# A change to a kernel

A Trainium2 kernel in raw Bass. Each change is traced through the code before it is run; then its result is given, and at the end why.

## The inputs

The reference program's inputs, by name, type and shape:

~~~text
x: float32 [16, 512, 256]
adj: float32 [512, 512]
L0_gnn_Wq: float32 [256, 256]
L0_gnn_Wk: float32 [256, 256]
L0_gnn_Wv: float32 [256, 256]
L1_gnn_weight: float32 [256, 256]
L1_gnn_bias: float32 [256]
L2_gnn_w3_w: float32 [256, 512]
L2_gnn_w3_b: float32 [256]
L2_gnn_u3_w: float32 [256, 256]
L2_gnn_u3_b: float32 [256]
L2_gnn_w4_w: float32 [256, 512]
L2_gnn_w4_b: float32 [256]
L2_gnn_w5_w: float32 [256, 512]
L2_gnn_w5_b: float32 [256]
L2_gnn_u5_w: float32 [256, 256]
L2_gnn_u5_b: float32 [256]
L3_gnn_Wq: float32 [256, 256]
L3_gnn_bq: float32 [256]
L3_gnn_Wk: float32 [256, 256]
L3_gnn_bk: float32 [256]
L3_gnn_Wv: float32 [256, 256]
L3_gnn_bv: float32 [256]
L3_gnn_Wo: float32 [256, 256]
L3_gnn_bo: float32 [256]
~~~

## The kernel

This version passes the check below. Parts that the changes do not touch are left out, as marked.

~~~python
import numpy as np
from contextlib import ExitStack
import concourse.bass as bass
from concourse import mybir
F32 = mybir.dt.float32
F32R = mybir.dt.float32r
ALU = mybir.AluOpType
ACT = mybir.ActivationFunctionType
AX = mybir.AxisListType
P = 128
LANES = 2
STEPS = 3
HEADS = 8
EPS = 1e-5
NEG = 1.0e9
def gnn_stack(nc, x, adj, wq0, wk0, wv0, w1, b1, w3, bw3, u3, bu3, w4, bw4, w5, bw5, u5, bu5,
              wq, bq, wk, bk, wv, bv, wo, bo, out):
    B, N, D = x.shape
    NT = N // P
    DT = D // P
    ITERS = B // LANES
    HD = D // HEADS
    PAIRS = HEADS // 2
    HEADJOBS = LANES * HEADS
    QT = NT * HEADJOBS
    UNIT = 2 * DT * N
    LT = (NT - 1) * HEADJOBS
    RING = 3 * NT
# ... lines 29 to 31 left out
    with ExitStack() as ctx:
        def sb(name, shape, dt=F32):
            return ctx.enter_context(nc.sbuf_tensor(name, shape, dt))
        def sem(name):
            return ctx.enter_context(nc.semaphore(name))
        def sems(name, n=LANES):
            return [sem(f"{name}{k}") for k in range(n)]
# ... lines 39 to 42 left out
        W = {n: sb(f"W_{n}", [P, 2, DT, D], F32R) for n in wnames}
# ... lines 44 to 47 left out
        crow = sb("crow", [P, D])
# ... lines 49 to 56 left out
        xn = sb("xn", [P, LANES, NT, D])
# ... lines 58 to 68 left out
        ra = sb("ra", [P, 11 * UNIT - N], F32R)
        pt_whole = sb("pt_whole", [P, N])
        def fview(word, a, b):
            return fa[:, word:word + a * b].rearrange("p (a b) -> p a b", a=a)
        def rview(unit, a, b, units=1):
            return ra[:, unit * UNIT:(unit + units) * UNIT].rearrange("p (s a b) -> p s a b", a=a, b=b)
        def f32(v):
            return v.bitcast(F32)
        H, L = 0, 1
        XNS = [rview(0, NT, D), rview(1, NT, D)]
        HTS = [rview(2, DT, N), rview(3, DT, N)]
        AB = [rview(4, DT, N), rview(5, DT, N)]
        RELH = [ra[:, (2 + l) * UNIT:(3 + l) * UNIT].rearrange("p (a b) -> p a b", a=NT) for l in range(2)]
        RELL = [ra[:, (4 + l) * UNIT:(5 + l) * UNIT].rearrange("p (a b) -> p a b", a=NT) for l in range(2)]
        STK = rview(0, 2, N, units=2)
        SRC = [rview(2, 4, N, units=2), rview(4, 4, N, units=2)]
        VP = ra[:, 6 * UNIT:8 * UNIT].rearrange("p (a e c) -> p a e c", e=2, c=P)
        X3T = rview(8, DT, N)
        PT = ra[:, 9 * UNIT:].rearrange("p (s b) -> p s b", b=N)
        REL = [fview(0, NT, N), fview(NT * N, NT, N)]
        XS = [fview(0, NT, D), fview(NT * N, NT, D)]
        hT = [fview(0, DT, N), fview(DT * N, DT, N)]
        tr, tz, thv = [fview((2 + k) * DT * N, DT, N) for k in range(3)]
        SC = fview(0, RING, N)
        XIN = [fview(2 * NT * N + l * NT * D, NT, D) for l in range(LANES)]
        assert (HEADJOBS - 2) % 3 == 2
        ps = ctx.enter_context(nc.psum_tensor("ps", [P, 8, N], F32))
        def pair(b):
            return ps[:, b:b + 2, :]
        Y = (6, 4)
        QK = ((2, 3, 4, 5), (4, 5, 6, 7))
        def natural(b):
            return ps[:, b:b + 2, :].rearrange("p b (t d) -> p (b t) d", d=D)
        adj_in = sem("adj_loaded"); w0_in = sem("layer_0_weights_loaded"); w2_in = sem("layer_2_weights_loaded")
        w3_in = sem("other_weights_loaded"); c_dve = sem("dve_chain")
        VIA_PSUM = ["g0", "wv0", "w4", "wd", "w5", "u3", "u5"]
        WT_BANK = [4, 5, 6, 7, 0, 1, 2]
        DIRECT = ["w1", "wk", "wv", "wo", "wq"]
        s_act = sem("setup_act"); s_dve = sem("setup_dve"); s_pe = sem("setup_pe"); s_pool = sem("setup_pool")
        NW, ND = len(VIA_PSUM), len(DIRECT)
# ... lines 109 to 120 left out
        u_ps = sems("u_ps"); u_h = sems("u_h"); u_l = sems("u_l"); o_ps = sems("o_ps")
        ln_v = sems("ln_var"); ln_r = sems("ln_rstd")
        x1s_f = sems("x1_scaled"); x1_r = sems("x1_ready"); x1s_h = sems("x1s_h"); x1s_l = sems("x1s_l"); xb_r = sems("x1_plus_bias")
        t_ps = sems("t_ps"); t_h = sems("t_h"); t_l = sems("t_l"); o1_ps = sems("o1_ps")
        x2_r = sems("x2_ready")
# ... lines 126 to 134 left out
        vv_ps = sems("v_ps"); vv_h = sems("v_h"); vv_l = sems("v_l")
# ... lines 136 to 142 left out
        CHAIN = 48 + 8
        W3_LOADS = 4 + 8 + 7 + 2
        gates = {"dve": sem("dve_gate"), "pool": sem("pool_gate"), "sp": sem("sp_gate")}
        def settle(eng, who):
            eng.sem_inc(gates[who], 1)
# ... lines 148 to 156 left out
        def _(sp):
            def rows(ap):
                return ap.rearrange("(t p) d -> p t d", p=P)
            sp.dma_start(adj_n[:, :, :], rows(adj)).then_inc(adj_in, 16)
            for group, loads in ((w0_in, ((stk0, wk0), (stq0, wq0), (stv0, wv0))),
                                 (w2_in, ((st4, w4), (st3, w3), (st5, w5), (stu3, u3), (stu5, u5))),
                                 (w3_in, ((stq, wq), (st1, w1), (stkk, wk), (stvv, wv)))):
                for dst, src in loads:
                    sp.dma_start(dst, rows(src)).then_inc(group, 16)
            wo_rows = wo.rearrange("(j e p) d -> e p j d", e=2, p=HD)
            bv_rows = bv.rearrange("(j e p) -> e p j", e=2, p=HD)
# ... lines 168 to 180 left out
            with sp.Fori(0, ITERS) as it:
                for n in range(HEADJOBS):
# ... lines 183 to 192 left out
                    if n == HEADS + 5:
                        sp.wait_ge(x4_r[0], it + 1)
                        settle(sp, "sp")
                        sp.dma_start(ov[0][it], xn[:, 0, :, :]).then_inc(out_done[0], 16)
                sp.wait_ge(x4_r[1], it + 1)
                settle(sp, "sp")
                sp.dma_start(ov[1][it], xn[:, 1, :, :]).then_inc(out_done[1], 16)
            for l in range(LANES):
                sp.wait_ge(out_done[l], 16 * (ITERS + 1))
        @block.gpsimd
        def _(gp):
            nc.gpsimd.memset(ident[:, :], 0.0).then_inc(s_pool, 1)
            nc.gpsimd.memset(mhalf[:, 0:4], -0.5).then_inc(s_pool, 1)
            nc.gpsimd.memset(mhalf[:, 4:8], -1.0).then_inc(s_pool, 1)
            nc.gpsimd.memset(ones1[:, :], 1.0).then_inc(s_pool, 1)
            gp.wait_ge(s_pool, consts + 4)
            nc.gpsimd.affine_select(out=ident[:, :], in_=ident[:, :], compare_op=ALU.not_equal, fill=1.0,
                                    base=0, pattern=[[-1, P]], channel_multiplier=1).then_inc(s_pool, 1)
            gp.wait_ge(s_dve, deg + 1)
            nc.gpsimd.tensor_tensor(dtmp[:, 2, :], dtmp[:, 1, :], mhalf[:, 0:NT], ALU.pow).then_inc(s_pool, 1)
            def load_x(l, i, k):
                settle(gp, "pool")
                gp.dma_start(XIN[l], xv[l][i]).then_inc(x_in[l], 16)
            def split_x(l, k):
                gp.wait_ge(x_in[l], 16 * k + 16)
                settle(gp, "pool")
                nc.gpsimd.tensor_scalar(XNS[l][:, H], XIN[l], 1.0, 1.0, ALU.mult, ALU.mult).then_inc(xs_h[l], 1)
                gp.wait_ge(xs_h[l], k + 1)
                nc.gpsimd.tensor_tensor(XNS[l][:, L], XIN[l], f32(XNS[l][:, H]), ALU.subtract).then_inc(xs_l[l], 1)
            gp.wait_ge(s_pe, wt_ps + 2)
            for l in range(LANES):
                load_x(l, 0, 0)
            for l in range(LANES):
                split_x(l, 0)
            gp.wait_ge(w3_in, 16 * W3_LOADS)
            nc.gpsimd.tensor_scalar(stq, stq, float(HD) ** -0.5, 1.0, ALU.mult, ALU.mult).then_inc(s_pool, 1)
            for k, name in enumerate(DIRECT):
                gp.wait_ge(s_act, wd_h + k + 1)
                nc.gpsimd.tensor_tensor((Wo if name == "wo" else W[name])[:, L], direct[name],
                                        f32((Wo if name == "wo" else W[name])[:, H]), ALU.subtract).then_inc(s_pool, 1)
            gp.wait_ge(s_pool, wd_l + ND)
            gp.wait_ge(s_pe, crow_ps + 1)
            nc.gpsimd.tensor_scalar(mask[:, :, :], adj_n[:, :, :], -1.0, NEG, ALU.add, ALU.mult).then_inc(s_pool, 1)
            nc.gpsimd.memset(f32(ra[:, 6 * UNIT:8 * UNIT]), 0.0).then_inc(s_pool, 1)
            gp.wait_ge(s_dve, biases + 1)
            with gp.Fori(0, ITERS) as it:
                def rstd_of(l, k):
                    gp.wait_ge(ln_v[l], it * 4 + (k + 1))
                    nc.gpsimd.tensor_tensor(rstd[:, l, :], veps[:, l, :], mhalf[:, 0:NT],
                                            ALU.pow).then_inc(ln_r[l], 1)
                def squares(l):
                    gp.wait_ge(sq_f[l], it + 1)
                    for t in range(1, NT):
                        nc.gpsimd.tensor_tensor(REL[l][:, 0], REL[l][:, 0], REL[l][:, t],
                                                ALU.add).then_inc(sq_s[l], 1)
                        if t < NT - 1:
                            gp.wait_ge(sq_s[l], it * (NT - 1) + t)
                def rnorm_of(l):
                    gp.wait_ge(ssq_c[l], it + 1)
                    nc.gpsimd.tensor_tensor(rnorm[:, l, :], ssq[:, l, :], mhalf[:, 0:NT],
                                            ALU.pow).then_inc(rn_r[l], 1)
                def add_row(l, row, signal):
                    for t in range(NT):
                        ins = nc.gpsimd.tensor_tensor(xn[:, l, t], xn[:, l, t], row[:, :], ALU.add)
                    ins.then_inc(signal[l], 1)
                squares(0)
                rnorm_of(0)
                squares(1)
                rstd_of(0, 0)
                rnorm_of(1)
                gp.wait_ge(x1_r[0], it + 1)
                add_row(0, b1row, xb_r)
                rstd_of(1, 0)
                gp.wait_ge(x1_r[1], it + 1)
                add_row(1, b1row, xb_r)
                rstd_of(0, 1)
                rstd_of(1, 1)
                rstd_of(0, 2)
                rstd_of(1, 2)
                for l in range(LANES):
                    gp.wait_ge(x3_ps[l], it + 1)
                    add_row(l, crow, xc_r)
                for n in range(HEADJOBS):
                    for c in range(0, NT, 2):
                        gp.wait_ge(ex, it * QT + (n * NT + c + 2))
                        s0 = (n % 3) * NT + c
                        nc.gpsimd.tensor_tensor(rsum[:, s0:s0 + 2], esum[:, s0:s0 + 2], mhalf[:, 4:6],
                                                ALU.pow).then_inc(rs_r, 1)
                        gp.wait_ge(rs_r, it * (QT // 2) + ((n * NT + c) // 2 + 1))
                        settle(gp, "pool")
                        for t in range(2):
                            nc.gpsimd.tensor_scalar(SC[:, s0 + t], SC[:, s0 + t], rsum[:, s0 + t:s0 + t + 1], 1.0,
                                                    ALU.mult, ALU.mult).then_inc(nrm, 1)
                    if n == HEADS + 3:
                        rstd_of(0, 3)
                gp.wait_ge(pt_ps, it * QT + (QT - NT))
                for l in range(LANES):
                    load_x(l, (it + 1) % ITERS, it + 1)
                gp.wait_ge(sc_ps, it * QT + QT)
                for l in range(LANES):
                    split_x(l, it + 1)
                rstd_of(1, 3)
        @block.scalar
        def _(act):
            def copy(dst, src):
                return nc.scalar.copy(dst, src)
            def xT_hi(l, k):
                act.wait_ge(xT_ps[l], k + 1)
                copy(HTS[l][:, H], pair(4 * l)).then_inc(xT_h[l], 1)
            def y_hi(l, k):
                act.wait_ge(y_ps[l], k + 1)
                copy(AB[l][:, H], pair(Y[l])).then_inc(y_h[l], 1)
            for t in range(NT):
                act.wait_ge(s_pe, adjT_ps + t + 1)
# ... lines 307 to 315 left out
            for name in DIRECT:
                if name == "wq":
                    act.wait_ge(s_pool, wq_s + 1)
                copy((Wo if name == "wo" else W[name])[:, H], direct[name]).then_inc(s_act, 1)
            for l in range(LANES):
                y_hi(l, 0)
            act.wait_ge(s_dve, biases + 1)
            act.sem_inc(z_t, 1)
            act.sem_inc(v_t, 1)
            with act.Fori(0, ITERS) as it:
                v = it + 1
                def hi(dst, src, ready, signal, value=None):
                    act.wait_ge(ready, v if value is None else value)
                    copy(dst, src).then_inc(signal, 1)
                def rel_hi(l):
                    for c in range(2):
                        t = slice(2 * c, 2 * c + 2)
                        hi(RELH[l][:, t], REL[l][:, t], rel_f[l], rel_h[l], it * 2 + (c + 1))
                def square(l):
                    act.wait_ge(rel_l[l], v)
                    nc.scalar.activation(REL[l][:, :, :], REL[l][:, :, :], ACT.Square).then_inc(sq_f[l], 1)
                rel_hi(0)
                square(0)
                rel_hi(1)
                hi(AB[0][:, H], pair(0), u_ps[0], u_h[0], it * 2 + 2)
                square(1)
                hi(AB[1][:, H], pair(4), u_ps[1], u_h[1], it * 2 + 2)
                hi(XNS[0][:, H], XS[0], x1s_f[0], x1s_h[0])
                hi(AB[0][:, H], pair(0), t_ps[0], t_h[0])
                hi(XNS[1][:, H], XS[1], x1s_f[1], x1s_h[1])
                hi(AB[1][:, H], pair(4), t_ps[1], t_h[1])
                hi(XNS[0][:, H], xn[:, 0], x2_r[0], xn_h[0])
                hi(HTS[0][:, H], pair(0), hT_ps[0], hT_h[0])
                for j in range(STEPS):
                    for l in range(LANES):
                        m = it * 6 + (j * 2 + l + 1)
                        o = 1 - l
# ... lines 353 to 377 left out
                def qk_hi(l, i):
                    d, k = i // 2, i % 2
                    act.wait_ge(qk_ps[l], it * 4 + (i + 1))
                    nc.scalar.activation(SRC[l][:, d, 2 * k], ps[:, QK[l][i]], ACT.Identity,
                                         bias=cols[:, (BQ, BK)[k], d:d + 1]).then_inc(qk_h[l], 1)
                def v_hi(l, b):
                    act.wait_ge(s_pool, vp_zero + 1)
                    act.wait_ge(vv_ps[l], v)
                    src = natural(b).rearrange("p t (j e c) -> p (t j) e c", e=2, c=HD)
                    copy(VP[:, :, 0, 0:HD], src[:, :, 0])
                    copy(VP[:, :, 1, 2 * HD:3 * HD], src[:, :, 1]).then_inc(vv_h[l], 1)
                for i in range(4):
                    qk_hi(0, i)
                for n in range(-2, HEADJOBS + 1):
                    def prob_hi(q):
                        if 0 <= n < HEADJOBS:
                            if n > 0:
                                act.wait_ge(pv, it * QT + ((n - 1) * NT + q + 1))
                            hi(PT[:, 2 * q + H] if q < NT - 1 else pt_whole[:, :], ps[:, 4 + q], pt_ps, pt_h, it * QT + (n * NT + q + 1))
                    def exponentials(q):
                        if n + 2 < HEADJOBS:
                            g = ((n + 2) * NT + q) % RING
                            act.wait_ge(ttr, it * QT + ((n + 2) * NT + q + 1 + 2))
                            nc.scalar.activation(SC[:, g], SC[:, g], ACT.Exp, bias=nmax[:, g:g + 1], scale=-1.0,
                                                 accum_out=esum[:, g:g + 1]).then_inc(ex, 1)
                    prob_hi(0)
                    prob_hi(1)
                    exponentials(0)
                    if n == -1:
                        hi(X3T[:, H], pair(6), x3_ps[1], x3_h[1])
                    prob_hi(2)
                    exponentials(1)
                    if n == -2:
                        v_hi(0, 2)
                    exponentials(2)
                    exponentials(3)
                    prob_hi(3)
                    if n == -1:
                        for i in range(4):
                            qk_hi(1, i)
                    if n == HEADS:
                        v_hi(1, 0)
                for l in range(LANES):
# ... lines 421 to 424 left out
        def _(dve):
            TT, STT, TS = nc.vector.tensor_tensor, nc.vector.scalar_tensor_tensor, nc.vector.tensor_scalar
            steps = [0]
            def prep(ins):
                steps[0] += 1
                ins.then_inc(c_dve, 1)
            def settled():
                dve.wait_ge(c_dve, steps[0])
            def xT_lo(l, k):
                dve.wait_ge(xT_h[l], k + 1)
                TT(HTS[l][:, L], pair(4 * l), f32(HTS[l][:, H]), ALU.subtract).then_inc(xT_l[l], 1)
            def y_lo(l, k):
                dve.wait_ge(y_h[l], k + 1)
                TT(AB[l][:, L], pair(Y[l]), f32(AB[l][:, H]), ALU.subtract).then_inc(y_l[l], 1)
            dve.wait_ge(adj_in, 16)
            prep(nc.vector.reduce_sum(dtmp[:, 0, :], adj_n[:, :, :], AX.X))
            settled()
            TS(dtmp[:, 1, :], dtmp[:, 0, :], 1.2e-38, None, ALU.max).then_inc(s_dve, 1)
            for t in range(NT):
                dve.wait_ge(s_act, adjT_h + t + 1)
# ... lines 445 to 450 left out
            TT(st3[:, :, 0:D], st3[:, :, 0:D], st4[:, :, 0:D], ALU.subtract).then_inc(s_dve, 1)
            TT(st5[:, :, 0:D], st5[:, :, 0:D], st5[:, :, D:2 * D], ALU.add).then_inc(s_dve, 1)
            TS(stu5, stu5, 0.5, None, ALU.mult).then_inc(s_dve, 1)
            dve.wait_ge(s_pool, deg_r + 1)
            prep(TS(dtmp[:, 0, :], dtmp[:, 0, :], 0.0, None, ALU.is_gt))
# ... lines 456 to 461 left out
            dve.wait_ge(s_act, lo_sum + 1)
            TS(inexact[:, 1:2], inexact[:, 0:1], 0.0, None, ALU.not_equal).then_inc(s_dve, 1)
            for l in range(LANES):
                xT_lo(l, 0)
# ... lines 466 to 475 left out
            settled()
            TS(bvb[:, :, :], bvb[:, :, :], 0.5, None, ALU.mult).then_inc(s_dve, 1)
            prep(TS(cols[:, BZ, :], cols[:, BZ, :], 0.5, None, ALU.mult))
            prep(TS(cols[:, BR, :], cols[:, BR, :], 0.5, None, ALU.mult))
            settled()
            y_lo(0, 0)
            dve.wait_ge(s_pe, crow_ps + 1)
            TT(crow[:, :], crow[:, :], ps[:, 3, 0:D], ALU.add).then_inc(s_dve, 1)
            y_lo(1, 0)
            for _ in range(2):
                dve.sem_inc(ttr, 1)
            with dve.Fori(0, ITERS) as it:
                v = it + 1
                done = [0]
                def link(ins):
                    done[0] += 1
                    ins.then_inc(c_dve, 1)
                    dve.wait_ge(c_dve, it * CHAIN + (steps[0] + done[0]))
                def lo(dst, src, hi, wait_sem, value, signal):
                    dve.wait_ge(wait_sem, value)
                    TT(dst, src, f32(hi), ALU.subtract).then_inc(signal, 1)
                def statistics(l):
                    for t in range(NT):
                        ins = nc.vector.bn_stats(stats[:, l, t, :], xn[:, l, t, :])
                    link(ins)
                    settle(dve, "dve")
                    for t in range(NT):
                        ins = nc.vector.bn_aggr(mv[:, l, t, :], stats[:, l, t, :])
                    link(ins)
                    TS(veps[:, l, :], mv[:, l, :, 1], EPS, None, ALU.add).then_inc(ln_v[l], 1)
                def normalize(l, k, signal):
                    dve.wait_ge(ln_r[l], it * 4 + (k + 1))
                    if k == 0:
                        link(TT(rsd[:, l, :], rstd[:, l, :], dinv[:, :], ALU.mult))
                        for t in range(NT):
                            ins = TS(XS[l][:, t], xn[:, l, t], mv[:, l, t, 0:1], rsd[:, l, t:t + 1],
                                     ALU.subtract, ALU.mult)
                        ins.then_inc(x1s_f[l], 1)
                    for t in range(NT):
                        ins = TS(xn[:, l, t], xn[:, l, t], mv[:, l, t, 0:1], rstd[:, l, t:t + 1],
                                 ALU.subtract, ALU.mult)
                    ins.then_inc(signal[l], 1)
                def residual(l, b, scale, x):
                    for t in range(NT):
                        ins = STT(xn[:, l, t], natural(b)[:, t], scale[:, t:t + 1], x[:, t],
                                  ALU.mult, ALU.add)
                    link(ins)
                def rel_of(l):
                    dve.wait_ge(s_ps[l], v)
                    for c in range(2):
                        t = slice(2 * c, 2 * c + 2)
                        TT(REL[l][:, t], pair(4 * l + 2 * c), adj_n[:, t], ALU.mult).then_inc(rel_f[l], 1)
                    for c in range(2):
                        t = slice(2 * c, 2 * c + 2)
                        dve.wait_ge(rel_h[l], it * 2 + (c + 1))
                        ins = TT(RELL[l][:, t], REL[l][:, t], f32(RELH[l][:, t]), ALU.subtract)
                    ins.then_inc(rel_l[l], 1)
                def after_layer_0(l):
                    dve.wait_ge(ssq_ps[l], v)
                    nc.vector.tensor_copy(ssq[:, l, :], ps[:, 4 * l, 0:NT]).then_inc(ssq_c[l], 1)
                    dve.wait_ge(rn_r[l], v)
                    dve.wait_ge(o_ps[l], v)
                    dve.wait_ge(out_done[l], it * 16 + 16)
                    dve.wait_ge(s_pool, wd_l + ND)
                    residual(l, 4 * l + 2, rnorm[:, l], XIN[l])
                    statistics(l)
                def after_layer_1(l):
                    dve.wait_ge(o1_ps[l], v)
                    dve.wait_ge(xb_r[l], v)
                    residual(l, 4 * l + 2, dinv, xn[:, l])
                    statistics(l)
                    normalize(l, 1, x2_r)
                def enter_layer_2(l, b):
                    dve.wait_ge(hT_h[l], it * 3 + 1)
                    nc.vector.tensor_copy(hT[l], pair(b)).then_inc(h_f[l], 1)
                    TT(HTS[l][:, L], pair(b), f32(HTS[l][:, H]), ALU.subtract).then_inc(hT_l[l], 1)
                rel_of(0)
                rel_of(1)
                lo(AB[0][:, L], pair(0), AB[0][:, H], u_h[0], v, u_l[0])
                after_layer_0(0)
                lo(AB[1][:, L], pair(4), AB[1][:, H], u_h[1], v, u_l[1])
                normalize(0, 0, x1_r)
                lo(XNS[0][:, L], XS[0], XNS[0][:, H], x1s_h[0], v, x1s_l[0])
                after_layer_0(1)
                lo(AB[0][:, L], pair(0), AB[0][:, H], t_h[0], v, t_l[0])
                normalize(1, 0, x1_r)
                lo(XNS[1][:, L], XS[1], XNS[1][:, H], x1s_h[1], v, x1s_l[1])
                after_layer_1(0)
                lo(AB[1][:, L], pair(4), AB[1][:, H], t_h[1], v, t_l[1])
                lo(XNS[0][:, L], xn[:, 0], XNS[0][:, H], xn_h[0], it * 3 + 1, xn_l[0])
                enter_layer_2(0, 0)
                after_layer_1(1)
                def after_layer_2(l, count):
                    dve.wait_ge(tp_ps[l], count)
                    link(TT(xn[:, l], natural(6), xn[:, l], ALU.add))
                    statistics(l)
                def qk_lo(l, i):
                    d, k = i // 2, i % 2
                    dve.wait_ge(qk_h[l], it * 4 + (i + 1))
                    STT(SRC[l][:, d, 2 * k + L], ps[:, QK[l][i]], cols[:, (BQ, BK)[k], d:d + 1],
                        f32(SRC[l][:, d, 2 * k]), ALU.add, ALU.subtract).then_inc(qk_l[l], 1)
                for j in range(STEPS):
                    for l in range(LANES):
                        m = it * 6 + (j * 2 + l + 1)
                        o = 1 - l
                        last = l == 1 and j == STEPS - 1
                        lo(AB[0][:, L], pair(0), AB[0][:, H], a_h, m, a_l)
                        if j + l > 0 and not last:
                            lo(HTS[o][:, L], hT[o], HTS[o][:, H], hT_h[o], it * 3 + (j + 1 + l), hT_l[o])
                            lo(XNS[o][:, L], natural(6), XNS[o][:, H], xn_h[o], it * 3 + (j + 1 + l), xn_l[o])
                        if last:
                            after_layer_2(0, it * 3 + 3)
                        dve.wait_ge(r_t, m)
                        link(STT(tr, tr, 1.0, hT[l], ALU.add, ALU.mult))
                        link(nc.vector.tensor_copy(AB[1][:, H], tr))
                        TT(AB[1][:, L], tr, f32(AB[1][:, H]), ALU.subtract).then_inc(rh_l, 1)
                        if l == 0 and j == 0:
                            lo(XNS[1][:, L], xn[:, 1], XNS[1][:, H], xn_h[1], it * 3 + 1, xn_l[1])
# ... lines 594 to 601 left out
                        if last:
                            qk_lo(0, 0)
                            qk_lo(0, 1)
                        STT(hT[l], tz, 0.5, hT[l], ALU.mult, ALU.add).then_inc(h_f[l], 1)
                def v_lo(l, b):
                    dve.wait_ge(vv_h[l], v)
                    src = natural(b).rearrange("p t (j e c) -> p (t j) e c", e=2, c=HD)
                    TT(VP[:, :, 0, HD:2 * HD], src[:, :, 0], f32(VP[:, :, 0, 0:HD]), ALU.subtract)
                    TT(VP[:, :, 1, 3 * HD:4 * HD], src[:, :, 1], f32(VP[:, :, 1, 2 * HD:3 * HD]),
                       ALU.subtract).then_inc(vv_l[l], 1)
                def after_layer_3(l):
                    dve.wait_ge(yo_ps[l], v)
                    dve.wait_ge(xc_r[l], v)
                    TT(xn[:, l], natural(2), xn[:, l], ALU.add).then_inc(yo_r[l], 1)
                qk_lo(0, 2)
                qk_lo(0, 3)
                dve.wait_ge(s_pool, mask_r + 1)
                for n in range(-2, HEADJOBS + 1):
                    def masked(q):
                        if n + 2 < HEADJOBS:
                            g = ((n + 2) * NT + q) % RING
                            dve.wait_ge(sc_ps, it * QT + ((n + 2) * NT + q + 1))
                            if n >= 1 and q == 0:
                                dve.wait_ge(pt_ps, it * QT + n * NT)
                            settle(dve, "dve")
                            nc.vector.tensor_tensor_reduce(
                                out=SC[:, g], in0=ps[:, ((n + 2) * NT + q) % 2], in1=mask[:, q], scale=-1.0,
                                scalar=3.0e38, op0=ALU.add, op1=ALU.min, accum_out=nmax[:, g:g + 1]
                            ).then_inc(ttr, 1)
                    def prob_lo(q):
                        if 0 <= n < HEADJOBS:
                            lo(PT[:, 2 * q + L], ps[:, 4 + q], PT[:, 2 * q + H], pt_h, it * QT + (n * NT + q + 1), pt_l)
# ... lines 634 to 650 left out
                    if n >= 2 and n % 2 == 0:
# ... lines 652 to 654 left out
                        dve.wait_ge(pv, it * QT + n * NT)
                        link(nc.vector.tensor_copy(dst[:, tile, k + H], src))
                        TT(dst[:, tile, k + L], src, f32(dst[:, tile, k + H]), ALU.subtract).then_inc(ot_l, 1)
                    if n == HEADS:
                        v_lo(1, 0)
                        after_layer_3(0)
                    if n == HEADS + 1:
                        dve.wait_ge(yo_r[0], v)
                        statistics(0)
                    if n == HEADS + 2:
                        normalize(0, 3, x4_r)
                for l in range(LANES):
                    xT_lo(l, it + 1)
                after_layer_3(1)
                dve.wait_ge(yo_r[1], v)
                statistics(1)
# ... lines 671 to 675 left out
        def _(pe):
            mm = nc.tensor.matmul
            def mm3(dst, w_h, w_l, m_h, m_l, first, last, again=False):
                mm(dst, w_h, m_h, start=first, stop=False, skip_group_check=again)
                mm(dst, w_l, m_h, start=False, stop=False, skip_group_check=again)
                return mm(dst, w_h, m_l, start=False, stop=last, skip_group_check=again)
            def through(b, w, src, first=True, last=True, again=False):
                for o in range(DT):
                    c = slice(o * P, (o + 1) * P)
                    for d in range(DT):
                        ins = mm3(ps[:, b + o, :], w[:, H, d, c], w[:, L, d, c], src[:, H, d], src[:, L, d],
                                  first and d == 0, last and d == DT - 1, again)
                return ins
            def gather(b, xs, mh, ml, o):
                c = slice(o * P, (o + 1) * P)
                for t in range(NT):
                    ins = mm3(ps[:, b + o, :], xs[:, H, t, c], xs[:, L, t, c], mh[:, t], ml[:, t],
                              t == 0, t == NT - 1)
                return ins
            def gather_adj(b, xs):
                for o in range(DT):
                    mm(ps[:, b + o, :], xs[:, H, 0, o * P:(o + 1) * P], adjT[:, H, 0], start=True, stop=False)
                with pe.If(lo_words > 0):
                    for o in range(DT):
                        for t in range(NT):
                            mm(ps[:, b + o, :], xs[:, H, t, o * P:(o + 1) * P], adjT[:, L, t],
                               start=False, stop=False)
                for o in range(DT):
                    c = slice(o * P, (o + 1) * P)
                    for t in range(1, NT):
                        mm(ps[:, b + o, :], xs[:, H, t, c], adjT[:, H, t], start=False, stop=False)
                    for t in range(NT):
                        ins = mm(ps[:, b + o, :], xs[:, L, t, c], adjT[:, H, t], start=False, stop=t == NT - 1)
                return ins
            def to_natural(b, src, w):
                dst = natural(b)
                for t in range(NT):
                    c = slice(t * P, (t + 1) * P)
                    for d in range(DT):
                        ins = mm3(dst[:, t], src[:, H, d, c], src[:, L, d, c], w[:, H, d], w[:, L, d],
                                  d == 0, d == DT - 1)
                return ins
            def transpose_nodes(b, src):
                for d in range(DT):
                    for t in range(NT):
                        ins = nc.tensor.transpose(ps[:, b + d, t * P:(t + 1) * P], src[:, t, d * P:(d + 1) * P],
                                                  ident[:, :])
                return ins
            def transpose_features(b, src):
                dst = natural(b)
                for t in range(NT):
                    for d in range(DT):
                        ins = nc.tensor.transpose(dst[:, t, d * P:(d + 1) * P], src[:, d, t * P:(t + 1) * P],
                                                  ident[:, :])
                return ins
# ... lines 731 to 753 left out
            def x_transposed(l, k):
                pe.wait_ge(x_in[l], 16 * k + 16)
                transpose_nodes(4 * l, XIN[l]).then_inc(xT_ps[l], 1)
            def y_of(l, k):
                pe.wait_ge(xT_l[l], k + 1)
                through(Y[l], W["g0"], HTS[l]).then_inc(y_ps[l], 1)
# ... lines 760 to 773 left out
            with pe.Fori(0, ITERS) as it:
                v = it + 1
                def gram(l):
                    pe.wait_ge(y_l[l], v)
                    for t in range(NT):
                        c = slice(t * P, (t + 1) * P)
                        for d in range(DT):
                            ins = mm3(ps[:, 4 * l + t, :], HTS[l][:, H, d, c], HTS[l][:, L, d, c],
                                      AB[l][:, H, d], AB[l][:, L, d], d == 0, d == DT - 1)
                    ins.then_inc(s_ps[l], 1)
                def u_of(l, o):
                    if o == 0:
                        pe.wait_ge(rel_l[l], v)
                        pe.wait_ge(xs_l[l], v)
                    gather(4 * l, XNS[l], RELH[l], RELL[l], o).then_inc(u_ps[l], 1)
                def out_0(l):
                    pe.wait_ge(u_l[l], v)
                    pe.wait_ge(sq_s[l], it * (NT - 1) + (NT - 1))
                    for t in range(NT):
                        ins = mm(ps[:, 4 * l, t:t + 1], REL[l][:, 0, t * P:(t + 1) * P], ones1[:, :],
                                 start=True, stop=True)
                    ins.then_inc(ssq_ps[l], 1)
                    to_natural(4 * l + 2, AB[l], W["wv0"]).then_inc(o_ps[l], 1)
                def t_of(l):
                    pe.wait_ge(x1s_l[l], v)
                    gather_adj(4 * l, XNS[l]).then_inc(t_ps[l], 1)
                def out_1(l):
                    pe.wait_ge(s_pool, wd_l + ND)
                    pe.wait_ge(t_l[l], v)
                    to_natural(4 * l + 2, AB[l], W["w1"]).then_inc(o1_ps[l], 1)
                def h_transposed(l, b):
                    pe.wait_ge(x2_r[l], v)
                    transpose_nodes(b, xn[:, l]).then_inc(hT_ps[l], 1)
                gram(0)
                gram(1)
# ... lines 809 to 811 left out
                out_0(0)
                u_of(1, 1)
                out_0(1)
                t_of(0)
                out_1(0)
                t_of(1)
                h_transposed(0, 0)
                out_1(1)
                def x3_transposed(l, b):
                    pe.wait_ge(x3_r[l], v)
                    transpose_nodes(b, xn[:, l]).then_inc(x3_ps[l], 1)
                for j in range(STEPS):
                    for l in range(LANES):
                        m = it * 6 + (j * 2 + l + 1)
                        o = 1 - l
                        pe.wait_ge(xn_l[l], it * 3 + (j + 1))
                        if l == 0 and j == 0:
                            pe.wait_ge(hT_l[0], it * 3 + 1)
                        gather_adj(0, XNS[l]).then_inc(a_ps, 1)
                        pe.wait_ge(hT_l[l], it * 3 + (j + 1))
                        pe.wait_ge(z_t, m)
# ... lines 833 to 836 left out
                        pe.wait_ge(a_l, m)
                        through(2, W["w4"], AB[0], first=False).then_inc(r_ps, 1)
                        pe.wait_ge(v_t, m)
                        through(4, W["w5"], AB[0], last=False)
                        if l == 0 and j == 0:
                            h_transposed(1, 6)
                        pe.wait_ge(r_t, m)
                        through(2, W["wd"], AB[0], first=False, again=True).then_inc(z_ps, 1)
                        if l == 1 and j == STEPS - 1:
                            x3_transposed(0, 0)
                        pe.wait_ge(rh_l, m)
                        through(4, W["u5"], AB[1], first=False).then_inc(v_ps, 1)
                def qk_of(l, i):
                    w = W[("wq", "wk")[i % 2]]
                    c = slice(i // 2 * P, (i // 2 + 1) * P)
                    for d in range(DT):
                        ins = mm3(ps[:, QK[l][i], :], w[:, H, d, c], w[:, L, d, c], X3T[:, H, d], X3T[:, L, d],
                                  d == 0, d == DT - 1)
                    ins.then_inc(qk_ps[l], 1)
                pe.wait_ge(x3_l[0], v)
                pe.wait_ge(z_t, it * 6 + 7)
                qk_of(0, 0)
                qk_of(0, 1)
                pe.wait_ge(v_t, it * 6 + 7)
                qk_of(0, 2)
                qk_of(0, 3)
                pe.wait_ge(h_f[1], it * 4 + 4)
                transpose_features(6, hT[1]).then_inc(tp_ps[1], 1)
                pe.wait_ge(qk_l[0], it * 4 + 2)
                to_natural(2, X3T, W["wv"]).then_inc(vv_ps[0], 1)
                for n in range(-2, HEADJOBS + 1):
                    if 0 <= n < HEADJOBS:
                        pe.wait_ge(nrm, it * QT + (n + 1) * NT)
                    s = n - 1
                    pr = s // 2
                    if n >= 1:
# ... lines 873 to 881 left out
                    for k in range(NT):
# ... lines 883 to 886 left out
                        if n == 0:
                            pe.wait_ge(qk_l[1], it * 4 + (k + 1))
                        if 0 <= n < HEADJOBS:
                            for q in range(NT):
# ... lines 891 to 894 left out
                        if n >= 1:
                            w = VP[:, k * PAIRS + pr % PAIRS, s % 2, :]
                            dst = ps[:, 2 + pr % 2, :]
                            if k < NT - 1:
                                mm(dst, w, PT[:, 2 * k + H], start=s % 2 == 0 and k == 0, stop=False)
                                mm(dst, w, PT[:, 2 * k + L], start=False, stop=False).then_inc(pv, 1)
                            else:
                                mm(dst, f32(w), pt_whole[:, :], start=False, stop=s % 2 == 1).then_inc(pv, 1)
                        if n + 2 < HEADJOBS:
                            g = (n + 2) * NT + k
                            if k == 0:
                                slot = (n + 2) % 4
                                pe.wait_ge(stk[slot], it * (64 * HEADJOBS // 4) + 64 * ((n + 2) // 4 + 1))
                            pe.wait_ge(ttr, it * QT + (g + 1))
                            mm(ps[:, g % 2, :], STK[:, slot, 0, k * P:(k + 1) * P], STK[:, slot, 1, :],
                               start=True, stop=True).then_inc(sc_ps, 1)
                    if n == -2:
                        x3_transposed(1, 6)
                    if n == -1:
                        pe.wait_ge(x3_l[1], v)
                        for i in range(4):
                            qk_of(1, i)
                    if n == HEADS:
                        pe.wait_ge(ttr, it * QT + ((n + 3) * NT + 2))
                        to_natural(0, X3T, W["wv"]).then_inc(vv_ps[1], 1)
                    if n == HEADJOBS:
                        pe.wait_ge(ttr, it * QT + (QT + 2))
# ... lines 922 to 936 left out
_INS = ["x", "adj", "L0_gnn_Wq", "L0_gnn_Wk", "L0_gnn_Wv", "L1_gnn_weight", "L1_gnn_bias",
# ... lines 938 to 940 left out
def kernel(**inputs):
# ... lines 942 to 945 left out
    for name in _INS:
        a = np.ascontiguousarray(inputs[name])
        arrays[f"in_{name}"] = a
        args.append(nc.dram_tensor(f"in_{name}", a.shape, mybir.dt.from_np(a.dtype), kind="ExternalInput").ap())
    shape = tuple(inputs["x"].shape)
    args.append(nc.dram_tensor("out_0", shape, F32, kind="ExternalOutput").ap())
# ... lines 952 to 955 left out
~~~

## The check

Each version is built for the chip and then run in the instruction-level simulator with its race detector on. The run must end, and the outputs must be finite and agree with the reference within bounds. A version can fail by a data race, a semaphore race, a deadlock, NaN or inf, wrong values, a read of memory that it has not written, or a refusal by the build. The simulator fills memory that was never written with NaN and refuses most reads of bytes that still belong to an earlier tile. The race detector takes semaphore waits and drains, with what follows from them, as order. Queue order serves between TensorE's matmuls and transposes, except in the row-tile case below; on another engine it does not order a compute instruction's write after an earlier compute instruction's read, whatever the distance. It also counts as data races, when nothing orders them, two engines on one PSUM bank and 32-partition quadrant, reads included; two matmuls from different row tiles of one tiling mode into one bank and quadrant; and two Pool instructions in which different Q7 cores both read or both write the same 16 partitions, the cores being counted from each operand's start partition. A wait on an engine's compute instruction covers its earlier compute instructions. Most reads of SBUF or PSUM bytes last written under another tensor's name are refused, padding included.

## Change 1, to the kernel above

~~~diff
--- before.py
+++ after.py
@@ -78,6 +78,7 @@
         XNS = [rview(0, NT, D), rview(1, NT, D)]
         HTS = [rview(2, DT, N), rview(3, DT, N)]
         AB = [rview(4, DT, N), rview(5, DT, N)]
+        UB = [rview(8, DT, N), rview(9, DT, N)]
         RELH = [ra[:, (2 + l) * UNIT:(3 + l) * UNIT].rearrange("p (a b) -> p a b", a=NT) for l in range(2)]
         RELL = [ra[:, (4 + l) * UNIT:(5 + l) * UNIT].rearrange("p (a b) -> p a b", a=NT) for l in range(2)]
         STK = rview(0, 2, N, units=2)
@@ -268,10 +269,9 @@
                 rstd_of(0, 1)
                 rstd_of(1, 1)
                 rstd_of(0, 2)
+                gp.wait_ge(x3_ps[0], it + 1)
+                add_row(0, crow, xc_r)
                 rstd_of(1, 2)
-                for l in range(LANES):
-                    gp.wait_ge(x3_ps[l], it + 1)
-                    add_row(l, crow, xc_r)
                 for n in range(HEADJOBS):
                     for c in range(0, NT, 2):
                         gp.wait_ge(ex, it * QT + (n * NT + c + 2))
@@ -283,8 +283,13 @@
                         for t in range(2):
                             nc.gpsimd.tensor_scalar(SC[:, s0 + t], SC[:, s0 + t], rsum[:, s0 + t:s0 + t + 1], 1.0,
                                                     ALU.mult, ALU.mult).then_inc(nrm, 1)
-                    if n == HEADS + 3:
+                    if n == HEADS + 2:
                         rstd_of(0, 3)
+                    if 3 <= n < 3 + NT:
+                        if n == 3:
+                            gp.wait_ge(x3_ps[1], it + 1)
+                        nc.gpsimd.tensor_tensor(xn[:, 1, n - 3], xn[:, 1, n - 3], crow[:, :],
+                                                ALU.add).then_inc(xc_r[1], 1)
                 gp.wait_ge(pt_ps, it * QT + (QT - NT))
                 for l in range(LANES):
                     load_x(l, (it + 1) % ITERS, it + 1)
@@ -327,6 +332,9 @@
                 def hi(dst, src, ready, signal, value=None):
                     act.wait_ge(ready, v if value is None else value)
                     copy(dst, src).then_inc(signal, 1)
+                def hi_tiles(dst, b, ready, signal):
+                    for o in range(DT):
+                        hi(dst[:, H, o], ps[:, b + o], ready, signal, it * DT + (o + 1))
                 def rel_hi(l):
                     for c in range(2):
                         t = slice(2 * c, 2 * c + 2)
@@ -337,13 +345,13 @@
                 rel_hi(0)
                 square(0)
                 rel_hi(1)
-                hi(AB[0][:, H], pair(0), u_ps[0], u_h[0], it * 2 + 2)
+                hi_tiles(UB[0], 0, u_ps[0], u_h[0])
                 square(1)
-                hi(AB[1][:, H], pair(4), u_ps[1], u_h[1], it * 2 + 2)
+                hi_tiles(UB[1], 4, u_ps[1], u_h[1])
                 hi(XNS[0][:, H], XS[0], x1s_f[0], x1s_h[0])
-                hi(AB[0][:, H], pair(0), t_ps[0], t_h[0])
+                hi_tiles(AB[0], 0, t_ps[0], t_h[0])
                 hi(XNS[1][:, H], XS[1], x1s_f[1], x1s_h[1])
-                hi(AB[1][:, H], pair(4), t_ps[1], t_h[1])
+                hi_tiles(AB[1], 4, t_ps[1], t_h[1])
                 hi(XNS[0][:, H], xn[:, 0], x2_r[0], xn_h[0])
                 hi(HTS[0][:, H], pair(0), hT_ps[0], hT_h[0])
                 for j in range(STEPS):
@@ -403,15 +411,15 @@
                     prob_hi(0)
                     prob_hi(1)
                     exponentials(0)
-                    if n == -1:
-                        hi(X3T[:, H], pair(6), x3_ps[1], x3_h[1])
                     prob_hi(2)
                     exponentials(1)
                     if n == -2:
                         v_hi(0, 2)
+                    if n == -1:
+                        hi(X3T[:, H], pair(6), x3_ps[1], x3_h[1])
+                    prob_hi(3)
                     exponentials(2)
                     exponentials(3)
-                    prob_hi(3)
                     if n == -1:
                         for i in range(4):
                             qk_hi(1, i)
@@ -494,6 +502,8 @@
                 def lo(dst, src, hi, wait_sem, value, signal):
                     dve.wait_ge(wait_sem, value)
                     TT(dst, src, f32(hi), ALU.subtract).then_inc(signal, 1)
+                def lo_tile(dst, b, o, ready, signal):
+                    lo(dst[:, L, o], ps[:, b + o], dst[:, H, o], ready, it * DT + (o + 1), signal)
                 def statistics(l):
                     for t in range(NT):
                         ins = nc.vector.bn_stats(stats[:, l, t, :], xn[:, l, t, :])
@@ -530,9 +540,10 @@
                         dve.wait_ge(rel_h[l], it * 2 + (c + 1))
                         ins = TT(RELL[l][:, t], REL[l][:, t], f32(RELH[l][:, t]), ALU.subtract)
                     ins.then_inc(rel_l[l], 1)
-                def after_layer_0(l):
+                def norms(l):
                     dve.wait_ge(ssq_ps[l], v)
                     nc.vector.tensor_copy(ssq[:, l, :], ps[:, 4 * l, 0:NT]).then_inc(ssq_c[l], 1)
+                def after_layer_0(l):
                     dve.wait_ge(rn_r[l], v)
                     dve.wait_ge(o_ps[l], v)
                     dve.wait_ge(out_done[l], it * 16 + 16)
@@ -544,24 +555,30 @@
                     dve.wait_ge(xb_r[l], v)
                     residual(l, 4 * l + 2, dinv, xn[:, l])
                     statistics(l)
-                    normalize(l, 1, x2_r)
                 def enter_layer_2(l, b):
                     dve.wait_ge(hT_h[l], it * 3 + 1)
                     nc.vector.tensor_copy(hT[l], pair(b)).then_inc(h_f[l], 1)
                     TT(HTS[l][:, L], pair(b), f32(HTS[l][:, H]), ALU.subtract).then_inc(hT_l[l], 1)
                 rel_of(0)
                 rel_of(1)
-                lo(AB[0][:, L], pair(0), AB[0][:, H], u_h[0], v, u_l[0])
+                lo_tile(UB[0], 0, 0, u_h[0], u_l[0])
+                lo_tile(UB[0], 0, 1, u_h[0], u_l[0])
+                lo_tile(UB[1], 4, 0, u_h[1], u_l[1])
+                norms(0)
                 after_layer_0(0)
-                lo(AB[1][:, L], pair(4), AB[1][:, H], u_h[1], v, u_l[1])
+                lo_tile(UB[1], 4, 1, u_h[1], u_l[1])
                 normalize(0, 0, x1_r)
                 lo(XNS[0][:, L], XS[0], XNS[0][:, H], x1s_h[0], v, x1s_l[0])
+                norms(1)
                 after_layer_0(1)
-                lo(AB[0][:, L], pair(0), AB[0][:, H], t_h[0], v, t_l[0])
+                lo_tile(AB[0], 0, 0, t_h[0], t_l[0])
+                lo_tile(AB[0], 0, 1, t_h[0], t_l[0])
                 normalize(1, 0, x1_r)
                 lo(XNS[1][:, L], XS[1], XNS[1][:, H], x1s_h[1], v, x1s_l[1])
                 after_layer_1(0)
-                lo(AB[1][:, L], pair(4), AB[1][:, H], t_h[1], v, t_l[1])
+                lo_tile(AB[1], 4, 0, t_h[1], t_l[1])
+                lo_tile(AB[1], 4, 1, t_h[1], t_l[1])
+                normalize(0, 1, x2_r)
                 lo(XNS[0][:, L], xn[:, 0], XNS[0][:, H], xn_h[0], it * 3 + 1, xn_l[0])
                 enter_layer_2(0, 0)
                 after_layer_1(1)
@@ -580,6 +597,8 @@
                         o = 1 - l
                         last = l == 1 and j == STEPS - 1
                         lo(AB[0][:, L], pair(0), AB[0][:, H], a_h, m, a_l)
+                        if j + l == 0:
+                            normalize(1, 1, x2_r)
                         if j + l > 0 and not last:
                             lo(HTS[o][:, L], hT[o], HTS[o][:, H], hT_h[o], it * 3 + (j + 1 + l), hT_l[o])
                             lo(XNS[o][:, L], natural(6), XNS[o][:, H], xn_h[o], it * 3 + (j + 1 + l), xn_l[o])
@@ -611,7 +630,7 @@
                        ALU.subtract).then_inc(vv_l[l], 1)
                 def after_layer_3(l):
                     dve.wait_ge(yo_ps[l], v)
-                    dve.wait_ge(xc_r[l], v)
+                    dve.wait_ge(xc_r[l], v if l == 0 else it * NT + NT)
                     TT(xn[:, l], natural(2), xn[:, l], ALU.add).then_inc(yo_r[l], 1)
                 qk_lo(0, 2)
                 qk_lo(0, 3)
@@ -658,10 +677,9 @@
                     if n == HEADS:
                         v_lo(1, 0)
                         after_layer_3(0)
-                    if n == HEADS + 1:
                         dve.wait_ge(yo_r[0], v)
                         statistics(0)
-                    if n == HEADS + 2:
+                    if n == HEADS + 1:
                         normalize(0, 3, x4_r)
                 for l in range(LANES):
                     xT_lo(l, it + 1)
@@ -692,7 +710,7 @@
                     ins = mm3(ps[:, b + o, :], xs[:, H, t, c], xs[:, L, t, c], mh[:, t], ml[:, t],
                               t == 0, t == NT - 1)
                 return ins
-            def gather_adj(b, xs):
+            def gather_adj(b, xs, tile_done=None):
                 for o in range(DT):
                     mm(ps[:, b + o, :], xs[:, H, 0, o * P:(o + 1) * P], adjT[:, H, 0], start=True, stop=False)
                 with pe.If(lo_words > 0):
@@ -706,6 +724,8 @@
                         mm(ps[:, b + o, :], xs[:, H, t, c], adjT[:, H, t], start=False, stop=False)
                     for t in range(NT):
                         ins = mm(ps[:, b + o, :], xs[:, L, t, c], adjT[:, H, t], start=False, stop=t == NT - 1)
+                    if tile_done:
+                        ins.then_inc(tile_done, 1)
                 return ins
             def to_natural(b, src, w):
                 dst = natural(b)
@@ -787,19 +807,19 @@
                         pe.wait_ge(xs_l[l], v)
                     gather(4 * l, XNS[l], RELH[l], RELL[l], o).then_inc(u_ps[l], 1)
                 def out_0(l):
-                    pe.wait_ge(u_l[l], v)
+                    pe.wait_ge(u_l[l], it * DT + DT)
                     pe.wait_ge(sq_s[l], it * (NT - 1) + (NT - 1))
                     for t in range(NT):
                         ins = mm(ps[:, 4 * l, t:t + 1], REL[l][:, 0, t * P:(t + 1) * P], ones1[:, :],
                                  start=True, stop=True)
                     ins.then_inc(ssq_ps[l], 1)
-                    to_natural(4 * l + 2, AB[l], W["wv0"]).then_inc(o_ps[l], 1)
+                    to_natural(4 * l + 2, UB[l], W["wv0"]).then_inc(o_ps[l], 1)
                 def t_of(l):
                     pe.wait_ge(x1s_l[l], v)
-                    gather_adj(4 * l, XNS[l]).then_inc(t_ps[l], 1)
+                    gather_adj(4 * l, XNS[l], t_ps[l])
                 def out_1(l):
                     pe.wait_ge(s_pool, wd_l + ND)
-                    pe.wait_ge(t_l[l], v)
+                    pe.wait_ge(t_l[l], it * DT + DT)
                     to_natural(4 * l + 2, AB[l], W["w1"]).then_inc(o1_ps[l], 1)
                 def h_transposed(l, b):
                     pe.wait_ge(x2_r[l], v)
@@ -815,8 +835,8 @@
                 t_of(0)
                 out_1(0)
                 t_of(1)
+                out_1(1)
                 h_transposed(0, 0)
-                out_1(1)
                 def x3_transposed(l, b):
                     pe.wait_ge(x3_r[l], v)
                     transpose_nodes(b, xn[:, l]).then_inc(x3_ps[l], 1)
@@ -860,10 +880,10 @@
                 pe.wait_ge(v_t, it * 6 + 7)
                 qk_of(0, 2)
                 qk_of(0, 3)
+                pe.wait_ge(qk_l[0], it * 4 + 2)
+                to_natural(2, X3T, W["wv"]).then_inc(vv_ps[0], 1)
                 pe.wait_ge(h_f[1], it * 4 + 4)
                 transpose_features(6, hT[1]).then_inc(tp_ps[1], 1)
-                pe.wait_ge(qk_l[0], it * 4 + 2)
-                to_natural(2, X3T, W["wv"]).then_inc(vv_ps[0], 1)
                 for n in range(-2, HEADJOBS + 1):
                     if 0 <= n < HEADJOBS:
                         pe.wait_ge(nrm, it * QT + (n + 1) * NT)
@@ -900,6 +920,8 @@
                                 mm(dst, w, PT[:, 2 * k + L], start=False, stop=False).then_inc(pv, 1)
                             else:
                                 mm(dst, f32(w), pt_whole[:, :], start=False, stop=s % 2 == 1).then_inc(pv, 1)
+                        if n == -1 and k == 2:
+                            x3_transposed(1, 6)
                         if n + 2 < HEADJOBS:
                             g = (n + 2) * NT + k
                             if k == 0:
@@ -908,8 +930,6 @@
                             pe.wait_ge(ttr, it * QT + (g + 1))
                             mm(ps[:, g % 2, :], STK[:, slot, 0, k * P:(k + 1) * P], STK[:, slot, 1, :],
                                start=True, stop=True).then_inc(sc_ps, 1)
-                    if n == -2:
-                        x3_transposed(1, 6)
                     if n == -1:
                         pe.wait_ge(x3_l[1], v)
                         for i in range(4):
~~~

### Trace

**Step 1. Diff in order.**
- `UB`: new views of `ra` units 8 and 9, over `X3T` and the first four `PT` slots.
- Pool: lane 0's `crow` add moves before `rstd_of(1, 2)`. Lane 1's is split into jobs 3..6, giving four `xc_r[1]` increments. `rstd_of(0, 3)` moves to job 10.
- ACT: `hi_tiles` (banks b, b+1) for `u` into `UB` and `t` into `AB`. The `X3T` copy and `prob_hi(3)` are reordered.
- DVE: `lo_tile`, `norms` split out, `normalize(l, 1)` moved, the lane 1 `xc_r` wait rescaled, `statistics(0)` at n=8, `normalize(0, 3)` at n=9.
- PE: `t_ps` once per tile, waits of 2 on `u_l` and `t_l`, `out_1(1)` before `h_transposed(0, 0)`, the V product before the `tp` transpose, `x3_transposed(1, 6)` at n=-1, k=2.

**Step 2. Shapes and space.** NT=4, N=512, DT=2, D=256, so UNIT=2048 words. `ra` holds 11·2048−512 = 22016 words. `UB[1]` ends at 20480, inside it. Nothing is allocated. `dst[:, H, o]` and `ps[:, b + o]` are both [128, 512], legal for ACT and DVE.

**Step 3. Does UB overwrite live data?** The last `X3T` reader is PE's `to_natural(0, X3T, ...)` at n=8. The last `PT` readers are the matmuls at n=16. ACT writes `UB` only after the next iteration's `u_ps`, which PE signals later in its queue. The Trainium skill's TensorE page says matmuls complete in program order. DVE's reads of `PT` reach ACT through `pt_l`, PE and `u_ps`. In the other direction `out_0` reads `UB` before PE issues the `x3_ps` and `pt_ps` work that lets ACT refill those units. Closed for the loop. Setup staging views are left out, so an old staging tenant of units 8 and 9 cannot be settled and is not assumed.

**Step 4. Counts for u.** `u_of` increments `u_ps` twice per iteration. `hi_tiles` waits 1, 2 (it=0), 3, 4 (it=1), and 2·it+1, 2·it+2 at the last. `u_h` and `u_l` gain two. `out_0` waits `it * DT + DT`: 2, 4, and so on. ACT reads bank 0 while PE may write bank 1, which is another bank. PE's next write to bank 0 is the `ssq` matmul after `u_l`=2, which covers both ACT's and DVE's reads.

**Step 5. Can DVE stall on `lo_tile(UB[1], 4, 0, ...)` before `norms(0)`?** It needs `u_ps[1]`=1. Lines 809-811 are left out, but `u_of(1, 1)` stands after `out_0(0)`. If tile 0 is issued in those three lines, as the remaining calls require (the two lane 0 tiles and this one), `u_ps[1]`=1 precedes `out_0(0)`. ACT first runs `square(1)`, whose `rel_l[1]` came from `rel_of(1)`. DVE then handles tile 1 only after `after_layer_0(0)`. PE reaches `u_of(1, 1)` once `out_0(0)` is issued, and that needs only `u_l[0]`=2 and Pool's squares. No cycle.

**Step 6. Counts for t.** `gather_adj` signals `t_ps` at the end of each tile, after the conditional block; bank b gets no later matmul in that call. Two increments per iteration match `hi_tiles` and `out_1`'s wait. The layer 2 callers pass no semaphore and keep their `a_ps`. `AB[0]` overlays `RELL[0]`, whose PE readers precede `t_ps[0]` on the queue. `t_of(0)` overwrites the norm column in bank 0 only after `x1s_l[0]`, later than `norms(0)`. For lane 1, `norms(1)` precedes `x1s_l[1]`.

**Step 7. Layer 1 order.** DVE runs both `AB[1]` tiles, then `normalize(0, 1)`. Its `ln_r[0]`=2 needs Pool past `x1_r[1]`, already signalled. PE's `out_1(1)` now precedes `h_transposed(0, 0)` and needs `t_l[1]`=2, given before `normalize(0, 1)`. `after_layer_1(1)` then has its `o1_ps[1]`. `normalize(1, 1)` follows the first `a_l`. PE needs `x2_r[1]` only at `h_transposed(1, 6)`, after `a_l`. Banks 6 and 7 were read by `residual(1, 6, ...)` with a link before that signal. ACT's step lines are left out; the printed lane 1 `XNS` subtraction sits after `rh_l`, so no printed line asks for `x2_r[1]` before `a_h`. The number of links is unchanged, so the `CHAIN` offset still holds.

**Step 8. Pool crow adds.** Lane 0 waits `x3_ps[0]`, which needs `ln_r[0]`=3 from the preceding `rstd_of(0, 2)` and nothing from `rstd_of(1, 2)`. Lane 1 waits `x3_ps[1]` at job 3 and adds rows 0..3 at jobs 3, 4, 5, 6. DVE waits 4·it+4: 4, 8, and so on. Each write follows PE's read of `xn[:, 1]`, and DVE's normalisation precedes PE's read through `x3_r`. The Pool operands start at partition 0, so each Q7 core keeps its own partitions.

**Step 9. `rstd_of(0, 3)` against `normalize(0, 3)`.** DVE at the end of n=9 waits for Pool at job 10. Pool needs `ex` for job 10, which ACT makes at n=8 from `ttr` that DVE gives at n=8. `statistics(0)` at n=8 follows the `yo_r[0]` wait and supplies `ln_v[0]`. The offset of one job between the two is as before, with no ring.

**Step 10. `x3_transposed(1, 6)` at n=-1, k=2.** PE used to block on `x3_r[1]` before any job 1 scores, so DVE must produce it without them. The later request therefore cannot lack it. ACT's `X3T` copy now waits behind `exponentials(1)`, which needs `ttr` for g=5, hence `masked(1)`. PE has issued scores g=4 and g=5 before the transpose. Does DVE ask for `x3_h[1]` before `masked(1)`? That call is in lines 634-650, left out. In the old ACT order it had to follow `masked(0)`; its place relative to `masked(1)` is not shown. Lane 0's readers of `X3T` precede `x3_ps[1]` on PE. This stays the largest open point.

**Step 11. `prob_hi(3)` before `exponentials(2)` and `(3)`.** It waits `pt_ps` of job n and `pv` of job n-1. Those need `nrm` of job n, from exponentials at n-2, and `ttr` from DVE. Printed `masked` and `prob_lo` never wait on `ex`. PE at n needs no exponential of job n+2. Closed.

**Step 12. V product before `tp`.** `qk_l[0]`=2 comes from `qk_lo(0, 0)` and `qk_lo(0, 1)`, issued by DVE before the final `h_f[1]`. Banks 2 and 3 are thereby read out, and banks 6 and 7 are untouched by the move.

**Step 13. Forecast.** No printed line yields a race, a miscount or a ring. The riskiest new access is the `UB` write over `X3T` and `PT`, closed by `hi_tiles` waiting on `u_ps` after PE's earlier reads. The remaining doubt is the unseen DVE place of the `X3T` subtraction and the setup tenants of `ra`. A pass is the expected result.

Verdict before the run: it passes the check (chance of passing: 75 in 100).

### Result

The version passed the check.

## Why change 1 passed

A near version failed with a data race:

~~~text
RaceCondition: Single-core race (core 0)
WRITE(ra) without proper synchronization with prior op READ(ra) which is PE instruction #152, but this WRITE is only synchronized with PE instructions through #149.
Prior Instruction I-2673 :  PE Matmult out=[dt.float32@ps_set+512:[[4096, 128], [1, 512]]] in=[dt.float32r@ra_set+8192:[[22016, 128], [1, 512]], dt.float32r@ra_set+128:[[22016, 128], [1, 128]]] start_tensor_calc=False stop_tensor_calc=False tile_size=(128, 128) tile_position=(0, 0) 
Current Instruction I-770 : ACT TensorCopy wait:S[u_ps0]>=R[Activation_tmp_753] out=[dt.float32r@ra_set+8192:[[22016, 128], [1, 512]]] in=[dt.float32@ps_set:[[4096, 128], [1, 512]]]  update:S[u_h0]++1
~~~

From that version to this one:

~~~diff
--- before.py
+++ after.py
@@ -79,4 +79,5 @@
         HTS = [rview(2, DT, N), rview(3, DT, N)]
         AB = [rview(4, DT, N), rview(5, DT, N)]
+        UB = [rview(8, DT, N), rview(9, DT, N)]
         RELH = [ra[:, (2 + l) * UNIT:(3 + l) * UNIT].rearrange("p (a b) -> p a b", a=NT) for l in range(2)]
         RELL = [ra[:, (4 + l) * UNIT:(5 + l) * UNIT].rearrange("p (a b) -> p a b", a=NT) for l in range(2)]
@@ -345,7 +346,7 @@
                 square(0)
                 rel_hi(1)
-                hi_tiles(AB[0], 0, u_ps[0], u_h[0])
+                hi_tiles(UB[0], 0, u_ps[0], u_h[0])
                 square(1)
-                hi_tiles(AB[1], 4, u_ps[1], u_h[1])
+                hi_tiles(UB[1], 4, u_ps[1], u_h[1])
                 hi(XNS[0][:, H], XS[0], x1s_f[0], x1s_h[0])
                 hi_tiles(AB[0], 0, t_ps[0], t_h[0])
@@ -561,10 +562,10 @@
                 rel_of(0)
                 rel_of(1)
-                lo_tile(AB[0], 0, 0, u_h[0], u_l[0])
-                lo_tile(AB[0], 0, 1, u_h[0], u_l[0])
-                lo_tile(AB[1], 4, 0, u_h[1], u_l[1])
+                lo_tile(UB[0], 0, 0, u_h[0], u_l[0])
+                lo_tile(UB[0], 0, 1, u_h[0], u_l[0])
+                lo_tile(UB[1], 4, 0, u_h[1], u_l[1])
                 norms(0)
                 after_layer_0(0)
-                lo_tile(AB[1], 4, 1, u_h[1], u_l[1])
+                lo_tile(UB[1], 4, 1, u_h[1], u_l[1])
                 normalize(0, 0, x1_r)
                 lo(XNS[0][:, L], XS[0], XNS[0][:, H], x1s_h[0], v, x1s_l[0])
@@ -813,5 +814,5 @@
                                  start=True, stop=True)
                     ins.then_inc(ssq_ps[l], 1)
-                    to_natural(4 * l + 2, AB[l], W["wv0"]).then_inc(o_ps[l], 1)
+                    to_natural(4 * l + 2, UB[l], W["wv0"]).then_inc(o_ps[l], 1)
                 def t_of(l):
                     pe.wait_ge(x1s_l[l], v)
~~~

The easiest break is the split of the `u` copy. `hi_tiles` lets ACT start after the first of two `u_ps` increments, while `gather(..., o)` for tile 1 is still reading `RELH[l]` and `RELL[l]`. `RELL[0]` begins at unit 4, word 4·2048 = 8192, exactly where `AB[0]` begins.

The near version wrote `AB[0]` there. The message shows the pair: ACT TensorCopy I-770, waiting on `u_ps0`, writes `ra_set+8192`. PE Matmult I-2673 fills `ps_set+512`, bank 1, reading `ra_set+8192` as moving operand and `ra_set+128` from `XNS[0]`. It is PE #152; ACT was ordered only through #149. That fits the third matmul of tile 1, `mm(dst, w_h, m_l, ...)` at t=0.

`UB = [rview(8, DT, N), rview(9, DT, N)]` covers words 16384 to 20479. The gather reads units 0 to 5, so an early copy touches nothing it reads. Old users of units 8 and 9, `X3T` and `PT`, were read by PE before the next `u_ps`. Before the change `AB` was safe because the one copy waited for `it * 2 + 2`, both tiles. The per-tile `t` copy may stay in `AB`, since `gather_adj` reads `XNS` and `adjT`.

The deciding rule, from the message: a write needs synchronization covering every prior read of its bytes by another engine.

On a chip. No chip run of this version is shown, and a pass in the simulator leaves that open.

The trace in hindsight. Step 3 decided the forecast by ordering `UB` writes after the `X3T` and `PT` readers; Step 6 ordered `AB[0]` writes after the readers of `RELL[0]` for the `t` copies. The trace missed the central hazard: Step 4 tested tile 1 only for its PSUM bank and never asked whether its SBUF operands overlap the destination of the early copy. It therefore never said why `UB` exists. Step 5 inferred the `u_of` calls in left-out lines, Step 7 did not see ACT's step lines, Step 10 did not see the `X3T` subtraction, and Step 3 left setup staging open. The pass settles these doubts for the simulator.

To carry over. When a copy out of PSUM is split so that it starts after the first tile of a product, check its SBUF destination against every operand that the remaining tiles still read, not only the PSUM banks.
